# A change to a kernel

A Trainium2 kernel in Tile. Each change is traced through the code before it is run; then its result is given, and at the end why.

## The inputs

From the reference program:

~~~python
kernel_name = 'mk_decoder_postln_d4_seqx_r8_1b4884'
~~~

The reference program's inputs, by name, type and shape:

~~~text
x: float32 [128, 64, 128]
ctx_1024: float32 [128, 64, 128]
mask_BxS2_ik0: int32 [128, 64]
mask_Bx1xSxS2_bk0: bool [128, 1, 64, 64]
L0_attn_gate_w: float32 [128, 8]
L0_attn_gate_b: float32 [8]
L0_attn_w1: float32 [8, 128, 512]
L0_attn_b1: float32 [8, 512]
L0_attn_w2: float32 [8, 512, 128]
L0_attn_b2: float32 [8, 128]
L0_xattn_Wq: float32 [128, 128]
L0_xattn_bq: float32 [128]
L0_xattn_Wk: float32 [128, 128]
L0_xattn_bk: float32 [128]
L0_xattn_Wv: float32 [128, 128]
L0_xattn_bv: float32 [128]
L0_ffn_W1: float32 [512, 128]
L0_ffn_b1: float32 [512]
L0_ffn_W2: float32 [128, 512]
L0_ffn_b2: float32 [128]
L1_attn_Wq: float32 [128, 128]
L1_attn_Wk: float32 [128, 128]
L1_attn_Wv: float32 [128, 128]
L1_attn_Wo: float32 [128, 128]
L1_attn_lambda_q1: float32 [8]
L1_attn_lambda_k1: float32 [8]
L1_attn_lambda_q2: float32 [8]
L1_attn_lambda_k2: float32 [8]
L1_xattn_W_q: float32 [128, 128]
L1_xattn_W_k: float32 [128, 128]
L1_xattn_W_v: float32 [128, 128]
L1_xattn_b_v: float32 [128]
L1_xattn_W_o: float32 [128, 128]
L1_xattn_b_o: float32 [128]
L1_ffn_router_w: float32 [32, 128]
L1_ffn_router_b: float32 [32]
L1_ffn_weights1: float32 [32, 128, 32]
L1_ffn_bias1: float32 [32, 32]
L1_ffn_weights2: float32 [32, 32, 128]
L1_ffn_bias2: float32 [32, 128]
L2_attn_Wq: float32 [128, 128]
L2_attn_Wk: float32 [64, 128]
L2_attn_Wv: float32 [64, 128]
L2_attn_Wo: float32 [128, 128]
L2_attn_bo: float32 [128]
L2_xattn_q_w: float32 [128, 128]
L2_xattn_q_b: float32 [128]
L2_xattn_k_w: float32 [128, 128]
L2_xattn_k_b: float32 [128]
L2_xattn_v_w: float32 [128, 128]
L2_xattn_v_b: float32 [128]
L2_ffn_dw_kernel: float32 [128, 1, 3]
L2_ffn_dw_bias: float32 [128]
L2_ffn_pw_w: float32 [128, 128]
L2_ffn_pw_b: float32 [128]
L2_ffn_router_w: float32 [8, 128]
L2_ffn_router_b: float32 [8]
L2_ffn_expert_w: float32 [8, 128, 128]
L2_ffn_expert_b: float32 [8, 128]
L2_ffn_out_w: float32 [128, 128]
L2_ffn_out_b: float32 [128]
L2_ffn_norm_w: float32 [128]
L2_ffn_ff_down_w: float32 [32, 128]
L2_ffn_ff_down_b: float32 [32]
L2_ffn_ff_up_w: float32 [128, 32]
L2_ffn_ff_up_b: float32 [128]
L3_attn_W_qkva: float32 [384, 128]
L3_attn_gamma: float32 [128]
L3_xattn_Wq: float32 [128, 128]
L3_xattn_bq: float32 [128]
L3_xattn_Wk: float32 [128, 128]
L3_xattn_bk: float32 [128]
L3_xattn_Wv: float32 [128, 128]
L3_xattn_bv: float32 [128]
L3_xattn_Wo: float32 [128, 128]
L3_xattn_bo: float32 [128]
L3_ffn_wg: float32 [128, 8]
L3_ffn_W1: float32 [8, 128, 512]
L3_ffn_b1: float32 [8, 512]
L3_ffn_W2: float32 [8, 512, 128]
L3_ffn_b2: float32 [8, 128]
~~~

## The kernel

This version passes the check below. Parts that the changes do not touch are left out, as marked.

~~~python
import math
from contextlib import ExitStack
import numpy as np
import concourse.bass as bass
import concourse.tile as tile
from concourse import mybir
from concourse.masks import make_identity
from concourse._compat import with_exitstack
F32 = mybir.dt.float32
BF16 = mybir.dt.bfloat16
I32 = mybir.dt.int32
U8 = mybir.dt.uint8
AF = mybir.ActivationFunctionType
ALU = mybir.AluOpType
AX = mybir.AxisListType
PSUM = bass.MemoryType.PSUM
DRAM = bass.MemoryType.DRAM
P = 128
B, S, D = 128, 64, 128
NTOK = B * S
TPC = 4
CT = TPC * P
BPC = CT // S
NC = NTOK // CT
H, HD = 16, 8
FF, FK = 512, 4
E8, E32 = 8, 32
CAP = int(NTOK / E8 * 1.25) + 1
GR = 256
MOE_BATCHES = [range(0, 3), range(3, 8), range(8, 16)]
SWITCH_BATCHES = [range(0, 8), range(8, 16)]
LAMBDA_INIT = 0.8 - 0.6 * math.exp(-0.3 * 1)
LN_EPS = 1e-5
NEG = -1e30
SELBIG = float(2.0**100)
RSQRT_SEED = 1597463007.0
SPACES = {
    "wts": (8 * P, 3), "tab": (1024, 2), "h": (8 * 512, 2), "e": (2048, 2),
    "xT": (512, 2), "r": (512, 3), "qT": (512, 2), "kT": (BPC * (S + 2), 2), "o": (512, 2), "oT": (512, 2),
    "tmp": (512, 2), "t1": (320, 2), "ye": (512, 2),
}
LAYER_WEIGHTS = ["l0x", "l0f", "l1a", "l1x", "l1f", "l2a", "l2x", "l2f", "l3a", "l3x"]
def _rope_tables():
    f32 = np.float32
    inv = (1.0 / 10000.0 ** (np.arange(0, HD, 2, dtype=f32) / f32(HD))).astype(f32)
    pos = np.arange(S, dtype=f32)
    freqs = np.repeat(pos[:, None] * inv[None, :], 2, axis=-1)
    sv = ((np.arange(0, HD, 2, dtype=f32) + f32(0.4 * HD)) / f32(1.4 * HD)).astype(f32)
    power = (pos - S // 2) / f32(512.0)
    sc = (sv[None, :] ** power[:, None]).astype(f32)
    sc = np.concatenate([sc, sc], axis=-1)
    c, s = np.cos(freqs), np.sin(freqs)
    rows = [np.tile(t.T, (H, 1)) for t in (c * sc, s * sc, c * (1.0 / sc), s * (1.0 / sc))]
    return np.stack(rows, 1).astype(f32)
def _constants():
    f32 = np.float32
    p = np.arange(P)
    q, par = p % S, p // S
    k = np.arange(S)
    out = {}
    hmask = (p[:, None] // HD % 4 == np.arange(4)[None]).astype(f32)
    vm2 = (par[:, None] == np.arange(2)[None]).astype(f32)
    rev8 = np.broadcast_to(E8 - np.arange(E8), (P, E8)).astype(f32)
    rev32 = np.broadcast_to(E32 - np.arange(E32), (P, E32)).astype(f32)
    iota = np.broadcast_to(np.arange(P), (P, P)).astype(f32)
    token = (P * np.arange(NTOK // P)[None] + p[:, None]).astype(f32)
    out["small"] = np.concatenate([hmask, vm2, rev8, rev32, iota, token], 1)
    g, r = p // 32, p % 32
    at = r[:, None] + 32 * np.arange(2)[None]
    idh = (at[:, :, None] == k).astype(f32)
    keep = (k < at[:, :, None]) | ((at[:, :, None] == 0) & (k == 0))
    causal = np.where(keep, 0.0, NEG).astype(f32)
    slopes = 2.0 ** -(4 * g[:, None] + np.arange(4)[None] + 1.0)
    dist = np.abs(at[:, :, None] - k)
    alibi = -dist[:, :, None, :] * slopes[:, None, :, None]
    neg = -(r[:, None] % 16 == np.arange(16)[None]).astype(f32)
    one = (r[:, None] == np.arange(32)[None]).astype(f32)
# ... lines 78 to 91 left out
_SMALL = {}
# ... lines 93 to 96 left out
def _square(w):
    return w.reshape(P, -1, P)
def _tall(w):
    return w.reshape(-1, P, P).transpose(1, 0, 2)
_WEIGHTS = {
# ... lines 102 to 122 left out
_NBLOCKS = {"l0x": 3, "l0f": 8, "l1a": 6, "l1x": 4, "l1f": 16, "l2a": 4, "l2x": 3, "l2f": 11, "l3a": 3, "l3x": 4}
_COLS = [
# ... lines 125 to 146 left out
_ROWS = [
# ... lines 148 to 161 left out
_ROW_WIDTH = {"gateb": 8, "l1frb": 32, "l2frb": 8, "lam": 32}
def _spans(names_widths):
    at, o = {}, 0
    for n, w in names_widths:
        at[n] = (o, o + w)
        o += w
    return at, o
_COL_AT, _NCOL = _spans([(n, w) for n, w, _ in _COLS])
_ROW_AT, _NROW = _spans([(n, _ROW_WIDTH.get(n, P)) for n, _ in _ROWS])
# ... lines 171 to 188 left out
def tile_decoder(ctx: ExitStack, tc: tile.TileContext, a, out):
    nc = tc.nc
    const = ctx.enter_context(tc.tile_pool(name="const", bufs=1))
    slots = ctx.enter_context(tc.tile_pool(name="slots", bufs=1))
    space = ctx.enter_context(tc.tile_pool(name="space", bufs=2))
    sm = ctx.enter_context(tc.tile_pool(name="sm", bufs=2))
    psA = ctx.enter_context(tc.tile_pool(name="psA", bufs=5, space=PSUM))
    psB = ctx.enter_context(tc.tile_pool(name="psB", bufs=3, space=PSUM))
    dram = ctx.enter_context(tc.tile_pool(name="dram", bufs=1, space=DRAM))
    mm = nc.tensor.matmul
    V, A, G = nc.vector, nc.scalar, nc.gpsimd
# ... lines 200 to 202 left out
    def resident(name, shape, src, eng=None):
        t = const.tile(shape, F32, tag=name, name=name)
        (eng or nc.sync).dma_start(out=t, in_=src)
        return t
    def work(tag, shape=(P, 512), name=None, dt=F32):
        width, bufs = SPACES[tag]
        t = space.tile([P, width], F32, tag=tag, name=name or tag, bufs=bufs)
        n = math.prod(shape[1:])
        t = t if dt == F32 else t.bitcast(dt)
        t = t[: shape[0], :n]
        if len(shape) > 2:
            ax = "abcd"[: len(shape) - 1]
            t = t.rearrange(f"p ({' '.join(ax)}) -> p {' '.join(ax)}", **dict(zip(ax[1:], shape[2:])))
        return t
    X = [const.tile([P, TPC, D], F32, tag=f"x{c}", name=f"x{c}") for c in range(NC)]
# ... lines 218 to 221 left out
    def slot(n, shape, name):
        return slots.tile(list(shape), F32, tag=f"slot{n}", name=name)
# ... lines 224 to 227 left out
    W = {}
    def load_weights(n):
        if 0 < n < 11:
            name = LAYER_WEIGHTS[n - 1]
            parts = []
            for o in range(0, _NBLOCKS[name], 8):
                k = min(8, _NBLOCKS[name] - o)
                parts.append(work("wts", (P, k, P), f"w_{name}{o}"))
                nc.sync.dma_start(out=parts[-1], in_=a["w_" + name][:, o : o + k, :])
            W[n] = parts[0] if len(parts) == 1 else parts
    def table(name, shape, src):
        t = work("tab", shape, name)
        nc.sync.dma_start(out=t, in_=src)
        return t
    def col(n):
        return cols[:, _COL_AT[n][0] : _COL_AT[n][1]]
    def row(n):
        return rows[:, _ROW_AT[n][0] : _ROW_AT[n][1]]
    def sc(n):
        return small[:, _SMALL[n][0] : _SMALL[n][1]]
    ident = const.tile([P, P], F32, tag="ident", name="ident")
    make_identity(nc, ident)
    def bank(name):
        return psB.tile([P, 512], F32, tag="m", name=name)
    def wide(name):
        return psA.tile([P, 512], F32, tag="s", name=name)
    def transposed(src, name, bias=None, scale=None, pad=False):
        ps = bank(f"{name}_ps")
        for t in range(TPC):
            nc.tensor.transpose(ps[:, t * P : (t + 1) * P], src[:, t, :], ident)
        dst = work(name)
        if bias is not None:
            A.activation(dst, ps, AF.Identity, bias=bias)
        elif scale is not None:
            A.activation(dst, ps, AF.Identity, scale=scale)
        else:
            A.copy(dst, ps)
        return dst
    def rsqrt(v, n, name):
        y = sm.tile([P, n], F32, tag=f"rsy{n}", name=f"{name}_y")
        u = sm.tile([P, n], F32, tag=f"rsu{n}", name=f"{name}_u")
        b = sm.tile([P, n], I32, tag=f"rsb{n}", name=f"{name}_b")
        V.tensor_single_scalar(b, v.bitcast(I32), 1, ALU.logical_shift_right)
        V.tensor_scalar(y.bitcast(I32), b, -1.0, RSQRT_SEED, ALU.mult, ALU.add)
        for _ in range(3):
            V.tensor_tensor(u, y, y, ALU.mult)
            V.scalar_tensor_tensor(u, u, -0.5, v, ALU.mult, ALU.mult)
            V.scalar_tensor_tensor(y, u, 1.5, y, ALU.add, ALU.mult)
        return y
    def ln_stats(r, v):
        st = sm.tile([P, TPC, 6], F32, tag="lnst", name="lnst")
        mv = sm.tile([P, TPC, 2], F32, tag="lnmv", name="lnmv")
        for t in range(TPC):
            V.bn_stats(st[:, t, :], r[:, t, :])
        for t in range(TPC):
            V.bn_aggr(mv[:, t, :], st[:, t, :])
        V.tensor_scalar(v, mv[:, :, 1], LN_EPS, None, ALU.add)
        return mv
    def ln_apply(c, r, mv, y, store=False, on_act=False):
        if on_act:
            s = sm.tile([P, TPC], F32, tag="lns", name="lns")
            V.scalar_tensor_tensor(s, mv[:, :, 0], -1.0, y, ALU.mult, ALU.mult)
        for t in range(TPC):
            if on_act:
                A.activation(X[c][:, t, :], r[:, t, :], AF.Identity, bias=s[:, t : t + 1], scale=y[:, t : t + 1])
            else:
                G.tensor_scalar(X[c][:, t, :], r[:, t, :], mv[:, t, 0:1], y[:, t : t + 1], ALU.subtract, ALU.mult)
        if store:
            nc.sync.dma_start(out=out_v[c], in_=X[c])
    def layernorm(c, r, store=False, on_act=False):
        v = sm.tile([P, TPC], F32, tag="lnv", name="lnv")
        mv = ln_stats(r, v)
        ln_apply(c, r, mv, rsqrt(v, TPC, "ln"), store, on_act)
    def with_bias(c, name):
        xb = work("r", (P, TPC, D), "xb")
        G.tensor_tensor(xb, X[c], row(name)[:, None, :].to_broadcast([P, TPC, D]), ALU.add)
        return xb
    def add_norm(c, y, base=None):
        r = work("r", (P, TPC, D)) if base is None else base
        V.tensor_tensor(r, y.rearrange("p (t d) -> p t d", t=TPC), X[c] if base is None else base, ALU.add)
        layernorm(c, r)
    def pipelined(items, first, second):
        state = None
        for i in items:
            new = first(i)
            if state is not None:
                second(*state)
            state = (i, new)
        second(*state)
    def first_of(l, n, revn, shape, name, s=None, oh=None):
        m = sm.tile([P, 32, 1], F32, tag="fo_m", name=f"{name}_m")[:, : shape[1]]
        full = [*shape, n]
        V.tensor_reduce(m[:, :, 0], l, AX.X, ALU.max)
        if s is None:
            s = sm.tile(full, F32, tag=f"fo_s{shape[1]}_{n}", name=f"{name}_s")
            oh = sm.tile(full, F32, tag=f"fo_o{shape[1]}_{n}", name=f"{name}_o", bufs=4)
        V.tensor_tensor(s, l, m.to_broadcast(full), ALU.is_equal)
        V.tensor_tensor(s, s, sc(revn)[:, None, :].to_broadcast(full), ALU.mult)
        k = sm.tile([P, 32, 1], F32, tag="fo_k", name=f"{name}_k")[:, : shape[1]]
        V.tensor_reduce(k[:, :, 0], s, AX.X, ALU.max)
        V.tensor_tensor(oh, s, k.to_broadcast(full), ALU.is_equal)
        return oh, m
    def logits(srcT, w, n, bias, name, l=None):
        ps = bank(f"{name}_ps")
        for t in range(TPC):
            mm(ps[:, t * n : (t + 1) * n], srcT[:, t * P : (t + 1) * P], w, start=True, stop=True)
        if l is None:
            l = sm.tile([P, TPC, n], F32, tag=f"lg{n}", name=name)
        v = ps[:, : TPC * n].rearrange("p (t e) -> p t e", t=TPC)
        V.tensor_tensor(l, v, bias[:, None, :].to_broadcast([P, TPC, n]), ALU.add)
        return l
    def top2(l, name):
        full = [P, TPC, E8]
        o1, m1 = first_of(l, E8, "rev8", [P, TPC], f"{name}1")
        V.scalar_tensor_tensor(l, o1, NEG, l, ALU.mult, ALU.add)
        o2, m2 = first_of(l, E8, "rev8", [P, TPC], f"{name}2")
        d = sm.tile([P, TPC, 1], F32, tag="t2d", name=f"{name}_d")
        V.tensor_tensor(d, m1, m2, ALU.subtract)
        p = sm.tile([P, 2, TPC, 1], F32, tag="t2p", name=f"{name}_p")
        A.activation(p[:, 0], d, AF.Sigmoid)
        A.activation(p[:, 1], d, AF.Sigmoid, scale=-1.0)
        w = sm.tile(full, F32, tag="t2w", name=f"{name}_w")
        V.tensor_tensor(w, o1, p[:, 0].to_broadcast(full), ALU.mult)
        V.tensor_tensor(o2, o2, p[:, 1].to_broadcast(full), ALU.mult)
        V.tensor_tensor(w, w, o2, ALU.add)
        return w
    class Sorted:
        def __init__(s, which, top, batches, src, wg, bias, act, cap=None, store=False):
            s.which, s.top, s.batches, s.src, s.wg, s.bias, s.act, s.cap, s.store = which, top, batches, src, wg, bias, act, cap, store
            s.at, s.loaded, s.done, s.carry = {}, {}, set(), None
            s.rout = [dram.tile([s.count(b) * GR, D], F32, tag=f"{which}_rout{b}", name=f"{which}_rout{b}") for b in range(len(batches))]
            s.items = [(b, g) for b in range(len(batches)) for g in range(s.count(b))]
            s.n, s.last = 0, None
        def count(s, b):
            return (s.top * len(s.batches[b]) * CT + E8 * (GR - 1)) // GR
        def plan_steps(s, b):
            return 2 + len(s.batches[b]) * (1 + s.top)
        def plan(s, b):
            cs, K = s.batches[b], s.top
            T, G_ = len(cs) * TPC, s.count(b)
            full = [P, T, E8]
            R = [work("tab", (P, 4, T * E8), f"plan{n}") for n in range(2)]
            LG, sc_, o1, o2, ahead, ts, x, oh = (R[k // 4][:, k % 4].rearrange("p (t e) -> p t e", t=T) for k in range(8))
            for i, c in enumerate(cs):
                xT = transposed(X[c], "xT")
                ps = bank("lg_ps")
                for t in range(TPC):
                    mm(ps[:, t * E8 : (t + 1) * E8], xT[:, t * P : (t + 1) * P], col(s.wg), start=True, stop=True)
                to, l = LG[:, i * TPC : (i + 1) * TPC], ps[:, : TPC * E8].rearrange("p (t e) -> p t e", t=TPC)
                if s.bias:
                    V.tensor_tensor(to, l, row(s.bias)[:, None, :].to_broadcast([P, TPC, E8]), ALU.add)
                else:
                    V.tensor_copy(to, l)
                yield
            share = sm.tile([P, 2, 32], F32, tag=f"plw{b}", name="plw", bufs=1)[:, :K, :T]
            _, m1 = first_of(LG, E8, "rev8", [P, T], "p1", sc_, o1)
            if K == 2:
                V.scalar_tensor_tensor(LG, o1, NEG, LG, ALU.mult, ALU.add)
                _, m2 = first_of(LG, E8, "rev8", [P, T], "p2", sc_, o2)
                d = sm.tile([P, 32], F32, tag="pld", name="pld", bufs=1)[:, :T]
                V.tensor_tensor(d, m1[:, :, 0], m2[:, :, 0], ALU.subtract)
                A.activation(share[:, 0], d, AF.Sigmoid)
                A.activation(share[:, 1], d, AF.Sigmoid, scale=-1.0)
                V.tensor_tensor(oh, o1, o2, ALU.add)
            else:
                V.tensor_tensor(x, LG, m1.to_broadcast(full), ALU.subtract)
                A.activation(x, x, AF.Exp)
                V.tensor_reduce(share[:, 0], x, AX.X, ALU.add)
                V.reciprocal(share[:, 0], share[:, 0])
                oh = o1
            inn, tot = bank("in_ps"), bank("tot_ps")
            ohf = oh.rearrange("p t e -> p (t e)")
            mm(inn[:, : T * E8], sq[:, 1, :], ohf, start=True, stop=True)
            mm(tot[:, : T * E8], sq[:, 2, :], ohf, start=True, stop=True)
            yield
            V.tensor_copy(ts, tot[:, : T * E8].rearrange("p (t e) -> p t e", t=T))
            ones = x.rearrange("p t e -> p (t e)")
            V.memset(ones, 1.0)
            for e in range(E8):
                V.tensor_tensor_scan(ahead[:, :, e], ones[:, :T], ts[:, :, e], 0.0, ALU.mult, ALU.add)
            n = sm.tile([P, 3, E8], F32, tag="pln", name="pln")
            ni = sm.tile([P, E8], I32, tag="plni", name="plni")
            V.tensor_scalar(n[:, 0], ahead[:, T - 1, :], float(GR - 1), None, ALU.add)
            V.tensor_copy(ni, n[:, 0])
            V.tensor_single_scalar(ni, ni, GR.bit_length() - 1, ALU.logical_shift_right)
            V.tensor_copy(n[:, 0], ni)
            V.tensor_tensor_scan(n[:, 1], ones[:, :E8], n[:, 0], 0.0, ALU.mult, ALU.add)
            V.tensor_tensor(n[:, 2], n[:, 1], n[:, 0], ALU.subtract)
            V.tensor_scalar(n[:, 2], n[:, 2], float(GR), None, ALU.mult)
            if s.cap:
                carry = sm.tile([P, E8], F32, tag="plr", name="plr")
                if s.carry is None:
                    V.tensor_copy(carry, ahead[:, T - 1, :])
                else:
                    V.tensor_tensor(carry, ahead[:, T - 1, :], s.carry, ALU.add)
            V.tensor_tensor(ahead, ahead, ts, ALU.subtract)
            V.tensor_tensor(ahead, ahead, inn[:, : T * E8].rearrange("p (t e) -> p t e", t=T), ALU.add)
            pos = sm.tile([P, 2, 32], F32, tag="plp", name="plp", bufs=1)[:, :K, :T]
            if s.cap:
                V.tensor_tensor(sc_, o1, ahead, ALU.mult) if s.carry is None else (
                    V.tensor_tensor(sc_, ahead, s.carry[:, None, :].to_broadcast(full), ALU.add),
                    V.tensor_tensor(sc_, o1, sc_, ALU.mult),
                )
                s.carry = carry
                V.tensor_reduce(pos[:, 0], sc_, AX.X, ALU.add)
                V.tensor_scalar(pos[:, 0], pos[:, 0], float(s.cap), None, ALU.is_lt)
                V.tensor_tensor(share[:, 0], share[:, 0], pos[:, 0], ALU.mult)
            V.tensor_tensor(ahead, ahead, n[:, 2][:, None, :].to_broadcast(full), ALU.add)
            where = sm.tile([P, 2, 32], I32, tag=f"pli{b}", name="pli", bufs=1)[:, :K, :T]
            for k, o in enumerate((o1, o2)[:K]):
                V.tensor_tensor(sc_, o, ahead, ALU.mult)
                V.tensor_reduce(pos[:, k], sc_, AX.X, ALU.add)
            V.tensor_copy(where, pos)
            hl = sm.tile([P, 2, 2, 32], I32, tag="plhi", name="plhi", bufs=1)[:, :, :K, :T]
            hf = sm.tile([P, 2, 2, 32], F32, tag="plhf", name="plhf", bufs=1)[:, :, :K, :T]
            V.tensor_single_scalar(hl[:, 0], where, 7, ALU.logical_shift_right)
            V.tensor_single_scalar(hl[:, 1], where, P - 1, ALU.bitwise_and)
            V.tensor_copy(hf, hl)
            cmp = work("t1", (P, 40, E8), "plc")[:, :G_]
            V.tensor_tensor(
                cmp, n[:, 1][:, None, :].to_broadcast([P, G_, E8]), sc("iota")[:, :G_, None].to_broadcast([P, G_, E8]), ALU.is_le
            )
            gf = sm.tile([P, 40], F32, tag="plg", name="plg", bufs=1)[:, :G_]
            whose = sm.tile([P, 40], I32, tag=f"plh{b}", name="plh", bufs=1)[:, :G_]
            V.tensor_reduce(gf, cmp, AX.X, ALU.add)
            V.tensor_scalar(gf, gf, float(E8 - 1), None, ALU.min)
            V.tensor_copy(whose, gf)
            yield
            nb = 2 * G_
            tf = sm.tile([P, 80], F32, tag="pltf", name="pltf", bufs=1)[:, :nb]
            first = True
            for i in range(len(cs)):
                for k in range(K):
                    one = work("wts", (P, TPC, 2, P), "one")
                    for t in range(TPC):
                        n_ = i * TPC + t
                        V.tensor_scalar(one[:, t, 0, :], sc("iota"), hf[:, 1, k, n_ : n_ + 1], None, ALU.is_equal)
                        tok = sc("token")[:, s.first(b) + n_ : s.first(b) + n_ + 1]
                        V.tensor_scalar(one[:, t, 1, :nb], sc("iota")[:, :nb], hf[:, 0, k, n_ : n_ + 1], tok, ALU.is_equal, ALU.mult)
                    ps = bank("tok_ps")[:, :nb]
                    for t in range(TPC):
                        mm(ps, one[:, t, 0, :], one[:, t, 1, :nb], start=(t == 0), stop=(t == TPC - 1))
                    if first:
                        V.tensor_copy(tf, ps)
                    else:
                        V.tensor_tensor(tf, tf, ps, ALU.add)
                    first = False
                    if (i, k) == (len(cs) - 1, K - 1):
                        tokens = sm.tile([P, 80], I32, tag=f"plt{b}", name="plt", bufs=1)[:, :nb]
                        V.tensor_copy(tokens, tf)
                        s.at[b] = where, share, whose, tokens
                    yield
        def first(s, b):
            return s.batches[b][0] * TPC if s.src is not None and len(s.src) == 1 else 0
# ... lines 482 to 517 left out
        def output(s, n, hT):
            b, g = s.items[n]
            _, w2, v, _ = s.loaded.pop(n)
            y = bank("y")
            for i in range(2):
                for k in range(FK):
                    mm(y[:, i * P : (i + 1) * P], hT[:, k, i * P : (i + 1) * P], w2[:, k, :], start=(k == 0), stop=(k == FK - 1))
            yo = work("o", (P, 2, D), "yo")
            V.tensor_tensor(yo, y[:, :GR].rearrange("p (i d) -> p i d", i=2), v[:, FK:][:, None, :].to_broadcast([P, 2, D]), ALU.add)
            nc.sync.dma_start(out=s.rout[b][g * GR : (g + 1) * GR, :].rearrange("(i p) d -> p i d", p=P), in_=yo)
        def finish(s, b):
            where, share, _, _ = s.at[b]
            K, rows_ = s.top, s.count(b) * GR
            for i, c in enumerate(s.batches[b]):
                got = [work(tag, (P, TPC, D), "got") for tag in ("oT", "ye")[:K]]
                for t in range(TPC):
                    n = i * TPC + t
                    for k in range(K):
                        G.indirect_dma_start(
                            out=got[k][:, t, :], out_offset=None, in_=s.rout[b][:, :],
                            in_offset=bass.IndirectOffsetOnAxis(ap=where[:, k, n : n + 1], axis=0), bounds_check=rows_ - 1, oob_is_err=False,
                        )
                yield
                r = work("r", (P, TPC, D))
                for t in range(TPC):
                    n = i * TPC + t
                    V.scalar_tensor_tensor(r[:, t, :], got[0][:, t, :], share[:, 0, n : n + 1], X[c][:, t, :], ALU.mult, ALU.add)
                    if K == 2:
                        V.scalar_tensor_tensor(r[:, t, :], got[1][:, t, :], share[:, 1, n : n + 1], r[:, t, :], ALU.mult, ALU.add)
                layernorm(c, r, store=s.store, on_act=True)
                s.done.add(c)
                yield
        def all_groups(s):
            nb = len(s.batches)
            for n in range(2):
                s.fetch(n)
            for b in range(nb):
# ... lines 555 to 563 left out
                for g in range(total):
                    if s.n + 2 < len(s.items):
                        s.fetch(s.n + 2)
                    hT = s.hidden(s.n)
                    if s.last:
                        s.output(*s.last)
                    s.last = (s.n, hT)
                    s.n += 1
                    while done < -(-todo * (g + 1) * 6 // (total * 5)):
                        next(aside, None)
                        done += 1
                for _ in aside:
                    pass
            s.output(*s.last)
    moe = Sorted("l0", 2, MOE_BATCHES, [a["x"]], "gatew", "gateb", AF.Gelu_apprx_tanh)
    moe_end = moe.finish(len(MOE_BATCHES) - 1)
    def moe_top2():
        for _ in moe.plan(0):
            pass
        moe.all_groups()
    def moe_done(c):
        next(moe_end, None)
        next(moe_end, None)
        while c not in moe.done:
            next(moe_end)
    CTX = [None] * NC
    def load_context():
        for g in range(0, NC, 8):
            t = work("h", (P, 8 * TPC, D), "cin")
            for c in range(8):
                nc.sync.dma_start(out=t[:, c * TPC : (c + 1) * TPC, :], in_=c_in[g + c])
            for c in range(8):
                ps = bank("ctx_ps")
                for k in range(TPC):
                    nc.tensor.transpose(ps[:, k * P : (k + 1) * P], t[:, c * TPC + k, :], ident)
                CTX[g + c] = slot(g + c, (P, 512), f"ctx{g + c}")
                (A.copy if c % 2 else V.tensor_copy)(CTX[g + c], ps)
    def projected(w, srcT, name, bias=None):
        ps = bank(f"{name}_ps")
        mm(ps, w, srcT, start=True, stop=True)
        t = work(name)
        if bias is None:
            A.copy(t, ps)
        else:
            A.activation(t, ps, AF.Identity, bias=bias)
        return t
    def xattn_single():
        w = W[1]
        scale = 1.0 / math.sqrt(D)
        def scores(c):
# ... lines 614 to 618 left out
            s = psA.tile([P, TPC, S], F32, tag="s", name="s1_ps")
# ... lines 620 to 632 left out
            m = sm.tile([P, TPC, 1], F32, tag="m1", name="m1")
# ... lines 634 to 637 left out
            den = sm.tile([P, TPC], F32, tag="den1", name="den1")
# ... lines 639 to 661 left out
    def ffn_ternary():
        w = W[2]
        wt = work("tab", (P, 2, FK, P), "tern")
        for n in range(2):
            src = w[:, 4 * n : 4 * n + 4, :].rearrange("p k m -> p (k m)")
            t = work("tmp", (P, 512), "absw")
            s = sm.tile([P, 1], F32, tag="terns", name="terns")
# ... lines 669 to 681 left out
        def hidden(c):
            xT = transposed(X[c], "xT")
            xb = with_bias(c, "l0fb2")
            hT = work("h", (P, FK, 512), "hT")
            for k in range(0, FK, 2):
                ps = [wide("h_ps") for _ in range(2)]
                for j in range(2):
                    mm(ps[j], wt[:, 0, k + j, :], xT, start=True, stop=True)
                for j in range(2):
                    A.activation(hT[:, k + j, :], ps[j], AF.Gelu, bias=col("l0fb1")[:, k + j : k + j + 1])
            return hT, xb
        def output(c, state):
            hT, xb = state
            y = bank("y")
            for t in range(TPC):
                for k in range(FK):
                    mm(y[:, t * P : (t + 1) * P], hT[:, k, t * P : (t + 1) * P], wt[:, 1, k, :], start=(k == 0), stop=(k == FK - 1))
            add_norm(c, y, xb)
        pipelined(range(NC), hidden, output)
    half = const.tile([P, 816], BF16, tag="half", name="half")
# ... lines 702 to 705 left out
    identh = const.tile([P, P], BF16, tag="identh", name="identh")
    V.tensor_copy(identh, ident)
    VX = [const.tile([P, BPC * 8 * 34], F32, tag=f"vx{n}", name=f"vx{n}") for n in range(2)]
    def rows32(t, g):
        return t[32 * g : 32 * g + 32]
    def mha(prepare, wv, finish, mask=None, diff=False):
# ... lines 712 to 715 left out
        vxs = [v[:, : BPC * 8 * wide_v].rearrange("p (b n w) -> p b n w", b=BPC, n=8) for v in VX]
        for v in vxs:
            G.memset(v, 0.0)
            for i in range(2):
                G.tensor_copy(v[:, :, :, 2 * dh + i], sc("vm2")[:, i : i + 1, None].to_broadcast([P, BPC, 8]))
        def expanded(x, n, eb):
            for h in range(4):
                mine = sc("hmask")[:, h : h + 1]
                dst = eb[:, n, h, :]
                if h < 2:
                    A.activation(dst, x, AF.Identity, scale=mine)
                else:
                    (G if h == 2 else V).tensor_scalar(dst, x, mine, None, ALU.mult)
        def load(c):
            st[c] = {}
            st[c]["steps"] = prepare(c, st[c])
        def project(c):
            s = st[c]
            s["eb"] = work("h", (P, 2, 4, 512), "eb")
            for n in range(2):
                x = s["steps"](n)
                s["qk"[n]] = x
                expanded(x, n, s["eb"])
        def project_v(c):
            src, vx = st[c]["src"], vxs[c % 2]
            per = dh * 8
            ps = [bank("v_ps") for _ in range(BPC * per // 512)]
            nb = 512 // per
            for b in range(BPC):
                for i in range(2):
                    w = wv if diff else wv.rearrange("p (n i d) -> p i n d", n=8, i=2)[:, i]
                    mm(
                        ps[b // nb][i * S : (i + 1) * S, b % nb * per : (b % nb + 1) * per],
                        src[:, b * S : (b + 1) * S], w, start=True, stop=True,
                    )
            for n, v in enumerate(ps):
                for i in range(2):
                    q = slice(i * S, (i + 1) * S)
                    A.copy(
                        vx[q, n * nb : (n + 1) * nb, :, i * dh : (i + 1) * dh],
                        v[q].rearrange("p (b n d) -> p b n d", b=nb, n=8),
                    )
        def scores(c, hf):
            s = st[c]
            if hf == 0:
                s["m"] = sm.tile([P, 4, TPC, 4], F32, tag="m64", name="m64")
            ps = [wide(f"s{g}_ps") for g in range(4)]
            more = mask is not None
            for u in range(2):
                for j in range(2):
                    b = slice((4 * hf + 2 * u + j) * S, (4 * hf + 2 * u + j + 1) * S)
                    for g in range(4):
                        mm(
                            ps[g][j * S : (j + 1) * S, u * 256 : (u + 1) * 256].rearrange("p (h k) -> p h k", h=4),
                            rows32(s["q"], g)[:, b], rows32(s["eb"], g)[:, 1, :, b],
                            start=(u == 0), stop=(u == 1 and not more), skip_group_check=True,
                        )
            if more:
                mask(c, hf, ps, None)
            for g in range(4):
                V.tensor_reduce(
                    s["m"][:, g, 2 * hf : 2 * hf + 2, :].rearrange("p t h -> p (t h)"),
                    ps[g].rearrange("p (n k) -> p n k", k=S), AX.X, ALU.max,
                )
        def split_maxima(c):
            s = st[c]
            m = s["m"].rearrange("p g t h -> p g (t h)")
            hl = s["hl"] = sm.tile([P, 4, 2, 16], BF16, tag="hl", name="hl")
            V.tensor_copy(hl[:, :, 0, :], m)
            V.tensor_tensor(hl[:, :, 1, :], m, hl[:, :, 0, :], ALU.subtract)
        def maxima(c):
            s = st[c]
            ps = bank("mT_ps").bitcast(BF16)[:, :P]
            nc.tensor.transpose(ps, s["hl"].rearrange("p g n t -> p (g n t)"), identh)
            s["mT"] = sm.tile([P, P], BF16, tag="mT", name="mT")
            V.tensor_copy(s["mT"], ps)
        def weights(c, hf):
            s = st[c]
            ps = [wide(f"t{g}_ps") for g in range(4)]
            for u in range(2):
                for j in range(2):
                    b = slice((4 * hf + 2 * u + j) * S, (4 * hf + 2 * u + j + 1) * S)
                    for i in range(2):
                        for g in range(4):
                            mm(
                                ps[g][i * S : (i + 1) * S].rearrange("p (u a j q) -> p u a j q", u=2, a=2, j=2)[:, u, :, j, :],
                                rows32(s["k"], g)[:, b], rows32(s["eb"], g)[:, 0, i::2, b],
                                start=(u == 0 and j == 0), stop=False, skip_group_check=True,
                            )
            if mask is not None:
                mask(c, hf, None, ps)
            for u in range(2):
                for a_ in range(2):
                    for i in range(2):
                        n = 4 * (2 * hf + u) + 2 * a_ + i
                        for g in range(4):
                            mm(
                                ps[g][i * S : (i + 1) * S, (2 * u + a_) * P : (2 * u + a_ + 1) * P],
                                rows32(half, g)[:, 768 + n : 769 + n].to_broadcast([32, S]), rows32(s["mT"], g),
                                start=False, stop=(u == 1 and a_ == 1), skip_group_check=True,
                            )
            e = work("e", (P, 4, 512))
            for g in range(4):
                A.activation(e[:, g, :], ps[g], AF.Exp, scale=scale)
            s["e"] = s.get("e", []) + [e]
        def values(c, hf):
            s = st[c]
            if hf == 0:
                s["o"] = work("o", (P, TPC, D))
                s["tmp"] = work("ye", (P, 2, 8, 2, 16), "dtmp") if diff else None
            e, o, vx = s["e"][hf], s["o"], vxs[c % 2]
            ev = e.rearrange("p g (u a j q) -> p g u a j q", u=2, a=2, j=2)
            n_t = 1 if diff else 2
            for u0 in range(0, 2, n_t):
                ps = bank("av_ps")
                av = ps[:, : n_t * 8 * wide_v].rearrange("p (n w) -> p n w", w=wide_v)
                for u in range(u0, u0 + n_t):
                    for n in range(8):
                        for j in range(2):
                            mm(
                                av[j * S : (j + 1) * S, 8 * (u - u0) + n, :], ev[:, n // 2, u, n % 2, j, :],
                                vx[:, 2 * (2 * hf + u) + j, n, :], start=True, stop=True,
                            )
                rc = sm.tile([P, 8 * n_t, 2], F32, tag=f"rc{n_t}", name="rc")
                V.reciprocal(rc, av[:, :, 2 * dh :])
                src = av[:, :, : 2 * dh].rearrange("p n (i d) -> p n i d", i=2)
                t = 2 * hf + u0
                if diff:
                    V.tensor_scalar(rc[:, :, 1], rc[:, :, 1], nlam, None, ALU.mult)
                    d = s["tmp"][:, u0]
                    V.tensor_tensor(d, src, rc[:, :, :, None].to_broadcast([P, 8, 2, dh]), ALU.mult)
                    G.tensor_tensor(o[:, t, :].rearrange("p (n d) -> p n d", n=8), d[:, :, 0, :], d[:, :, 1, :], ALU.add)
                else:
                    dst = o[:, t : t + 2, :].rearrange("p t (n i d) -> p (t n) i d", n=8, i=2)
                    V.tensor_tensor(dst, src, rc[:, :, :, None].to_broadcast([P, 16, 2, dh]), ALU.mult)
        nlam = lam_neg() if diff else None
        on = range(NC)
        for c in range(-2, NC + 1):
            last = finish(c - 1, st[c - 1]) if c - 1 in on else iter(())
            if c in on:
                weights(c, 0)
            if c + 2 in on:
                load(c + 2)
            if c - 1 in on:
                values(c - 1, 1)
            if c + 1 in on:
                scores(c + 1, 0)
            next(last, None)
            if c + 1 in on:
                project_v(c + 1)
            if c in on:
                weights(c, 1)
                values(c, 0)
            if c + 1 in on:
                scores(c + 1, 1)
                split_maxima(c + 1)
            if c + 2 in on:
                project(c + 2)
            next(last, None)
            if c + 1 in on:
                maxima(c + 1)
            for _ in last:
                pass
            st.pop(c - 1, None)
    def out_projected(c, o, wo, bv=None, base=None, after=None):
        oT = transposed(o, "oT", bias=bv)
        xb = base() if base else None
        yield
        y = bank("y")
        for t in range(TPC):
            mm(y[:, t * P : (t + 1) * P], oT[:, t * P : (t + 1) * P], wo, start=True, stop=True)
        yield
        add_norm(c, y, xb)
        if after:
            after(c)
    def lam_neg():
        t = sm.tile([P, 2, HD], F32, tag="lamt", name="lamt")
        s = const.tile([P, 2], F32, tag="lams", name="lams")
        l = row("lam").rearrange("p (s n d) -> p s n d", s=2, n=2)
        V.tensor_tensor(t, l[:, 0], l[:, 1], ALU.mult)
        V.tensor_reduce(s, t, AX.X, ALU.add)
        A.activation(s, s, AF.Exp)
        n = const.tile([P, 1], F32, tag="nlam", name="nlam")
        V.tensor_tensor(n, s[:, 1:2], s[:, 0:1], ALU.subtract)
        V.tensor_scalar(n, n, -LAMBDA_INIT, None, ALU.add)
        return n
    def attn_diff():
        w = W[3]
        ps = bank("rot_ps")
        rot = work("tab", (P, 2, P), "wrot")
        for n in range(2):
            mm(ps[:, n * P : (n + 1) * P], w[:, 4 + n, :], sq[:, 0, :], start=True, stop=True)
        V.tensor_copy(rot, ps[:, : 2 * P].rearrange("p (n m) -> p n m", n=2))
        def rotated(xT, n):
            name = "qk"[n] + "T"
            full = [P, BPC, S]
            t = []
            for k, wk in enumerate((w[:, n, :], rot[:, n, :])):
                ps = bank(f"{name}_ps{k}")
                mm(ps, wk, xT, start=True, stop=True)
                d = work("tmp" if k else name, full, f"{name}{k}")
                V.tensor_tensor(d, ps.rearrange("p (b s) -> p b s", b=BPC), rope[:, 2 * n + k, None, :].to_broadcast(full), ALU.mult)
                t.append(d)
            G.tensor_tensor(t[0], t[0], t[1], ALU.add)
            return t[0].rearrange("p b s -> p (b s)")
        def prepare(c, s):
            xT = s["src"] = transposed(X[c], "xT")
            return lambda n: rotated(xT, n)
        def finish(c, s_):
            o = s_["o"]
            s = work("tmp", (P, TPC, D), "sq")
            V.tensor_tensor(s, o, o, ALU.mult)
            ms = sm.tile([P, TPC * 8], F32, tag="ms32", name="ms32")
            V.tensor_reduce(ms, s.rearrange("p t (h d) -> p (t h) d", h=8), AX.X, ALU.add)
            V.tensor_scalar(ms, ms, 1.0 / 16, 1e-5, ALU.mult, ALU.add)
            y = rsqrt(ms, TPC * 8, "rms")
            V.tensor_scalar(y, y, 1.0 - LAMBDA_INIT, None, ALU.mult)
            ov = o.rearrange("p t (h d) -> p (t h) d", h=8)
            V.tensor_tensor(ov, ov, y[:, :, None].to_broadcast([P, TPC * 8, 16]), ALU.mult)
            yield from out_projected(c, o, w[:, 3, :])
        mha(prepare, w[:, 2, :], finish, diff=True)
    def cross(w, bq, bk):
        def prepare(c, s):
            xT = transposed(X[c], "xT")
            s["src"] = CTX[c]
            return lambda n: (
                projected(w[:, 1, :], CTX[c], "kT", None if bk is None else col(bk)) if n
                else projected(w[:, 0, :], xT, "qT", None if bq is None else col(bq))
            )
        return prepare
    def everywhere(keys, other=False):
        def add(c, hf, s, t):
            for h in range(2):
                rows = idh[:, h, :]
                for x in range(2):
                    for g in range(4):
                        q = slice(x * S, (x + 1) * S)
                        if s:
                            k = rows32(keys, g)[:, h]
                            if not other:
                                mm(s[g][q], rows32(rows, g), k.to_broadcast([32, 8, S]), start=False, stop=(h == 1), skip_group_check=True)
                            else:
                                for u in range(2):
                                    mm(s[g][q, u * 256 : (u + 1) * 256], rows32(rows, g), k.rearrange("p h k -> p (h k)"), start=False, stop=(h == 1), skip_group_check=True)
                        elif not other:
                            mm(t[g][q], rows32(keys, g)[:, h, 0, :], rows32(rows, g)[:, None, :].to_broadcast([32, 8, S]), start=False, stop=False, skip_group_check=True)
                        else:
                            for u in range(2):
                                k = rows32(keys, g)[:, h, x::2, None, :].to_broadcast([32, 2, 2, S])
                                mm(t[g][q, u * 256 : (u + 1) * 256], rows32(rows, g), k, start=False, stop=False, skip_group_check=True)
        return add
    def xattn_causal():
        w = W[4]
        mha(
            cross(w, None, None), w[:, 2, :],
            lambda c, s: out_projected(c, s["o"], w[:, 3, :], bv=col("l1xbv"), base=lambda: with_bias(c, "l1xbo")),
            mask=everywhere(half[:, 128:256].rearrange("p (n h k) -> p n h k", n=2, h=1)),
        )
    def attn_alibi():
        w = W[6]
        def prepare(c, s):
            xT = s["src"] = transposed(X[c], "xT")
            return lambda n: projected(w[:, n, :], xT, "qk"[n] + "T")
        mha(
            prepare, w[:, 2, :],
            lambda c, s: out_projected(c, s["o"], w[:, 3, :], base=lambda: with_bias(c, "l2abo")),
            mask=everywhere(half[:, 256:768].rearrange("p (n h k) -> p n h k", n=2, h=4), other=True),
        )
    def xattn_padded():
        pi = work("tab", (P, 4, S), "padi", I32)
        for g in range(4):
            nc.sync.dma_start(out=pi[32 * g : 32 * g + 32], in_=a["kpad"].rearrange("(n r) k -> r n k", n=4))
        pad = work("t1", (P, 4, S), "padb", BF16)
        V.tensor_scalar(pad, pi, 0.0, NEG, ALU.is_gt, ALU.mult)
        one = work("tab", (P, 32, S // 2), "oneb").bitcast(BF16).rearrange("p a b -> p (a b)").rearrange("p (r k) -> p r k", r=32)
        V.tensor_copy(one, half[:, 784:816, None].to_broadcast([P, 32, S]))
        def mask(c, hf, s, t):
            for u in range(2):
                for j in range(2):
                    b = BPC * c + 4 * hf + 2 * u + j
                    if s:
                        for g in range(4):
                            mm(
                                s[g][j * S : (j + 1) * S, u * 256 : (u + 1) * 256],
                                rows32(one, g)[:, b % 32, :], rows32(pad, g)[:, b // 32, None, :].to_broadcast([32, 4, S]),
                                start=False, stop=(u == 1), skip_group_check=True,
                            )
                        continue
                    for i in range(2):
                        for g in range(4):
                            mm(
                                t[g][i * S : (i + 1) * S].rearrange("p (u a j q) -> p u a j q", u=2, a=2, j=2)[:, u, :, j, :],
                                rows32(pad, g)[:, b // 32, :], rows32(one, g)[:, b % 32, None, :].to_broadcast([32, 2, S]),
                                start=False, stop=False, skip_group_check=True,
                            )
        def finish(c, s):
            r = with_bias(c, "l2xbv")
            G.tensor_tensor(r, s["o"], r, ALU.add)
            yield
            layernorm(c, r)
        mha(cross(W[7], "l2xbq", "l2xbk"), W[7][:, 2, :], finish, mask=mask)
    def xattn_masked():
        w = W[10]
        rows_of = a["amask"].rearrange("(c b n r) k -> c r b n k", b=BPC, n=2, r=32)
        store = {}
        begin = cross(w, "l3xbq", "l3xbk")
        def prepare(c, s):
            m = work("t1", (P, BPC, 2, S // 4), "mu").bitcast(U8).rearrange("p b n k -> p (b n k)").rearrange("p (b n k) -> p b n k", b=BPC, n=2)
            for g in range(4):
                nc.sync.dma_start(out=m[32 * g : 32 * g + 32], in_=rows_of[c])
            then = begin(c, s)
            def step(n):
                if n == 0:
                    f = work("ye", (P, BPC, 2, S // 2), "mf").bitcast(BF16).rearrange("p b n k -> p (b n k)")
                    f = store[c] = f.rearrange("p (b n k) -> p b n k", b=BPC, n=2)
                    V.tensor_scalar(f, m, 0.0, NEG, ALU.is_equal, ALU.mult)
                return then(n)
            return step
        def mask(c, hf, s, t):
            f = store[c]
            for h in range(2):
                for u in range(2):
                    for j in range(2):
                        b = 4 * hf + 2 * u + j
                        if s:
                            for g in range(4):
                                mm(
                                    s[g][j * S : (j + 1) * S, u * 256 : (u + 1) * 256],
                                    rows32(idh, g)[:, h, :], rows32(f, g)[:, b, h, None, :].to_broadcast([32, 4, S]),
                                    start=False, stop=(h == 1 and u == 1), skip_group_check=True,
                                )
                            continue
                        for i in range(2):
                            for g in range(4):
                                mm(
                                    t[g][i * S : (i + 1) * S].rearrange("p (u a j q) -> p u a j q", u=2, a=2, j=2)[:, u, :, j, :],
                                    rows32(f, g)[:, b, h, :], rows32(idh, g)[:, h, None, :].to_broadcast([32, 2, S]),
                                    start=False, stop=False, skip_group_check=True,
                                )
        mha(
            prepare, w[:, 2, :],
            lambda c, s: out_projected(c, s["o"], w[:, 3, :], bv=col("l3xbv"), base=lambda: with_bias(c, "l3xbo"), after=kept),
            mask=mask,
        )
    def ffn_routed():
        w = W[5]
        sel = work("tab", (P, 2, P), "selh", BF16)
        self32 = work("tmp", (P, 2, P), "sel32")
        nc.sync.dma_start(out=self32, in_=a["c_sel"])
        V.tensor_copy(sel, self32)
        b2 = work("tab", (P, D), "l1fb2")
        nc.sync.dma_start(out=b2[:E32], in_=a["l1b2"])
        st = {}
        def choose(c):
            xT = transposed(X[c], "xT")
            full = (P, TPC, E32)
            l = logits(xT, col("l1fr"), E32, row("l1frb"), "lg32", work("t1", full, "lg32"))
            oh, _ = first_of(l, E32, "rev32", [P, TPC], "rt", work("tmp", full, "rt_s"), work("o", full, "rt_o"))
            o = work("oT", (P, TPC, 4, E32), "oh4")
            V.tensor_copy(o, oh[:, :, None, :].to_broadcast([P, TPC, 4, E32]))
            st[c] = xT, o
        def spread(c):
            xT, o = st[c]
            ps = bank("oh_ps")
            for t in range(TPC):
                nc.tensor.transpose(ps[:, t * P : (t + 1) * P], o[:, t].rearrange("p g e -> p (g e)"), ident)
            ohT = work("qT", name="ohT")
            A.copy(ohT, ps)
            ohm = work("kT", name="ohm", dt=BF16)
            V.tensor_scalar(ohm, ps, -1.0, None, ALU.add)
            st[c] = xT, ohT, ohm
        def hidden(c):
            xT, _, ohm = st[c]
            hT = work("h", (P, 8, 512), "hT8")
# ... lines 1090 to 1099 left out
        def output(c, hT):
            ohT = st.pop(c)[1]
            y = bank("y")
            for t in range(TPC):
                q = slice(t * P, (t + 1) * P)
                for k in range(8):
                    mm(y[:, q], hT[:, k, q], w[1][:, k, :], start=(k == 0), stop=False)
                mm(y[:, q], ohT[:E32, q], b2[:E32], start=False, stop=True)
            r = work("r", (P, TPC, D))
            rf = r.rearrange("p t d -> p (t d)")
            V.scalar_tensor_tensor(rf, y, 0.0, X[c].rearrange("p t d -> p (t d)"), ALU.max, ALU.add)
            layernorm(c, r)
# ... lines 1112 to 1120 left out
    def ffn_conv():
# ... lines 1122 to 1148 left out
        def expert(ce):
            c, e = ce
            if e == 0:
                begin(c)
            ps = wide("ye_ps")
            mm(ps, w[(1 + e) // 8][:, (1 + e) % 8, :], st[c][0], start=True, stop=True)
            ye = work("ye")
            A.activation(ye, ps, AF.Silu, bias=col("l2fbe")[:, e : e + 1])
            return ye
        def combine(ce, ye):
            c, e = ce
            _, acc, rw = st[c]
            z = bank("z")
            for t in range(TPC):
                q = slice(t * P, (t + 1) * P)
                mm(z[:, q], ye[:, q], w[1][:, 1, :], start=True, stop=True)
            for t in range(TPC):
                V.scalar_tensor_tensor(acc[:, t, :], z[:, t * P : (t + 1) * P], rw[:, t, e : e + 1], acc[:, t, :], ALU.mult, ALU.add)
            if e == E8 - 1:
                end(c)
        def end(c):
# ... lines 1170 to 1172 left out
            ms = sm.tile([P, TPC], F32, tag="ms4", name="ms4")
# ... lines 1174 to 1191 left out
    def attn_scan():
        w = W[9]
        xs, hs, rs = {}, {}, {}
        def project(c):
            xT = transposed(xs.pop(c), "xT", scale=col("gamma"))
            q = bank("q_ps")
            mm(q, w[:, 0, :], xT, start=True, stop=True)
            ps = [wide("kva_ps") for _ in range(2)]
            for k in range(2):
                mm(ps[1 - k], w[:, 2 - k, :], xT, start=True, stop=True)
            g = work("qT", name="gate")
            A.activation(g, ps[1], AF.Sigmoid)
            G.memset(g.rearrange("p (b s) -> p b s", b=BPC)[:, :, 0:1], 0.0)
            h = hs[c] = work("kT", name="scan")
            V.tensor_tensor_scan(h, g, ps[0], 0.0, ALU.mult, ALU.add)
            V.tensor_tensor(h, h, q, ALU.mult)
        def recalled(c):
            h = hs.pop(c)
            y = bank("y")
            for t in range(TPC):
                q = slice(t * P, (t + 1) * P)
                nc.tensor.transpose(y[:, q], h[:, q], ident)
            r = rs[c] = work("r", (P, TPC, D))
            V.tensor_tensor(r, y.rearrange("p (t d) -> p t d", t=TPC), X[c], ALU.add)
        def squares(c):
            s = xs[c] = work("tmp", (P, TPC, D), "sq")
            A.activation(s, X[c], AF.Square)
        squares(0)
        for i in range(NC + 3):
            v = sm.tile([P, 2, TPC], F32, tag="lnv2", name="lnv2")
# ... lines 1222 to 1246 left out
    XD = [dram.tile([len(cs) * CT, D], F32, tag=f"xd{b}", name=f"xd{b}") for b, cs in enumerate(SWITCH_BATCHES)]
    switch = Sorted("l3", 1, SWITCH_BATCHES, XD, "wg", None, AF.Gelu, cap=CAP, store=True)
    switch_begin = switch.plan(0)
    def kept(c):
        for b, cs in enumerate(SWITCH_BATCHES):
            if c in cs:
                dst = XD[b][(c - cs[0]) * CT : (c - cs[0] + 1) * CT, :].rearrange("(t p) d -> p t d", p=P)
                nc.sync.dma_start(out=dst, in_=X[c])
        if c > SWITCH_BATCHES[0][-1]:
            for _ in range(3):
                next(switch_begin, None)
    def ffn_switch():
        for _ in switch_begin:
            pass
        switch.all_groups()
        for _ in switch.finish(len(SWITCH_BATCHES) - 1):
            pass
    steps = [
        moe_top2, xattn_single, ffn_ternary, attn_diff, xattn_causal, ffn_routed,
# ... lines 1266 to 1272 left out
def kernel(**inputs):
    import concourse.bacc as bacc
    from concourse.bass_utils import run_bass_kernel_spmd as run
    nc = bacc.Bacc("TRN2", target_bir_lowering=False, num_devices=1)
    arrays = {f"in_{n}_dram": v for n, v in _laid_out(inputs).items()}
    aps = {
        n[3:-5]: nc.dram_tensor(n, v.shape, mybir.dt.from_np(v.dtype), kind="ExternalInput").ap() for n, v in arrays.items()
    }
    out = nc.dram_tensor("out_0_dram", (NTOK, D), F32, kind="ExternalOutput").ap()
# ... lines 1282 to 1286 left out
~~~

## The check

Each version is built for the chip and then run in the instruction-level simulator with its race detector on. The run must end, and the outputs must be finite and agree with the reference within bounds. A version can fail by a data race, a semaphore race, a deadlock, NaN or inf, wrong values, a read of memory that it has not written, or a refusal by the build. The simulator fills memory that was never written with NaN and refuses most reads of bytes that still belong to an earlier tile. Tile gives a tile its slot at its first write; tiles of one tag take their slots in the order in which the code first writes them, while other ready work may be reordered; a deadlock over slots is found when the kernel is built.

## Change 1, to the kernel above

~~~diff
--- before.py
+++ after.py
@@ -1,5 +1,5 @@
 import math
-from contextlib import ExitStack
+from contextlib import ExitStack, nullcontext
 import numpy as np
 import concourse.bass as bass
 import concourse.tile as tile
@@ -788,7 +788,7 @@
             ps = bank("mT_ps").bitcast(BF16)[:, :P]
             nc.tensor.transpose(ps, s["hl"].rearrange("p g n t -> p (g n t)"), identh)
             s["mT"] = sm.tile([P, P], BF16, tag="mT", name="mT")
-            V.tensor_copy(s["mT"], ps)
+            return V.tensor_copy(s["mT"], ps).ins
         def weights(c, hf):
             s = st[c]
             ps = [wide(f"t{g}_ps") for g in range(4)]
@@ -872,10 +872,9 @@
             if c + 2 in on:
                 project(c + 2)
             next(last, None)
-            if c + 1 in on:
-                maxima(c + 1)
-            for _ in last:
-                pass
+            with tc.issue_after(maxima(c + 1)) if c + 1 in on else nullcontext():
+                for _ in last:
+                    pass
             st.pop(c - 1, None)
     def out_projected(c, o, wo, bv=None, base=None, after=None):
         oT = transposed(o, "oT", bias=bv)
@@ -1011,6 +1010,7 @@
         def finish(c, s):
             r = with_bias(c, "l2xbv")
             G.tensor_tensor(r, s["o"], r, ALU.add)
+            yield
             yield
             layernorm(c, r)
         mha(cross(W[7], "l2xbq", "l2xbk"), W[7][:, 2, :], finish, mask=mask)
~~~

### Trace

1. The hunks in order.
- Import: adds `nullcontext`; no buffer.
- `maxima`: returns the `.ins` of `V.tensor_copy(s["mT"], ps)`; tags "mT" (sm, 2 slots) and "m" (psB, 3 banks).
- `mha` loop: the drain of `last` moves inside `tc.issue_after(maxima(c + 1))`; adds NoSync edges on VectorE.
- `xattn_padded.finish`: a second `yield` before `layernorm(c, r)`; tags "r" (3 slots), "lnv", "lnst", "lnmv", "rsy4", "rsu4", "rsb4", and `X[c]`.

2. The `with` expression parses as `tc.issue_after(maxima(c + 1)) if c + 1 in on else nullcontext()`. With NC = 8192 // 512 = 16, c runs -2..16. At c = -2, -1 is not in `on`: `nullcontext`. At c = -1, `maxima(0)` runs and `last` is `iter(())`, so no edge. At c = 7, `maxima(8)` runs, then the tail of `finish(6)`. At c = 14, `maxima(15)` is the last call. At c = 15 and 16, `nullcontext` wraps the tails of `finish(14)` and `finish(15)`. `maxima` is called for 0..15, at the same trace position as before.

3. Can the new edges form a dependency cycle? Each edge points from a VectorE instruction traced inside the block to the `mT` copy traced before it, so all edges point backward in trace order. The copy needs `ps` from the transpose of `s["hl"]`, written by `split_maxima(c + 1)` from `scores(c + 1, ...)`. None of these reads `X[c - 1]` or `r` of chunk c - 1, so the copy needs nothing from the tail.

4. Can the copy wait on a slot that the tail frees? `mT(c + 1)` takes the slot of `mT(c - 1)`, last read in `weights(c - 1, 1)` on trip c - 1. For c = 7: `mT(8)` follows `mT(6)`, read on trip 6. That release precedes the tail.

5. The PSUM side. In `out_projected`, `y = bank("y")` is written at the second `next(last, None)`, and read by `add_norm` in the tail, which now queues behind the copy. Tag "m" first writes on trip c end with `y`, then `mT_ps`. `mT_ps` needs one free bank of 3 while `y` holds one. The earlier tiles include `qT_ps`/`kT_ps` of `project(c + 2)` and `av_ps`, whose readers (`A.copy`, `A.activation`, `V.tensor_tensor`, `V.reciprocal`) are traced before `maxima`. Of their destinations, "qT", "kT", "tmp" and "o" are freed by readers outside this trip's tail. Peak held for the chain: `y` plus `mT_ps`, 2 of 3 banks.

6. The tail of `xattn_masked` includes `after=kept`, which from c - 1 = 8 advances `switch_begin` three steps. Its VectorE instructions also gain the edge. They allocate "xT", "m", "tab", "wts" and "t1" tiles in an unchanged trace order, and none feeds `hl(c + 1)` or `mT_ps`, which were traced earlier.

7. The second `yield`. Before: first `next` traces `with_bias` and `G.tensor_tensor(r, s["o"], r, ALU.add)`, second `next` traces `layernorm`. After: the second `next` traces nothing and `for _ in last` traces `layernorm(c - 1, r)`. That loop runs under both context managers, so all 16 chunks, 15 at c = 16 included, are normalised. The only work that changes sides is `maxima(c + 1)`, which shares no tile with `layernorm`.

8. Who reads or writes `X[c - 1]` around the move? `with_bias` reads it at the first `next`, before `G.tensor_scalar(X[c][:, t, :], r[:, t, :], ...)` overwrites it. `load(c + 2)` reads `X[c + 2]`, another tile. The next layer is traced after `mha` returns, so it sees the normalised value; Tile orders these accesses by tile history.

9. Lifetime of `r`: one "r" tile per trip in `xattn_padded`, written at the first `next`, last read in the same trip's tail. With 3 slots, `r(6)` is released on trip 7 before `r(9)` needs its slot. `st.pop(c - 1, None)` follows the block, and `s["o"]` was read at the first `next`.

10. VectorE neighbours: the copy is now followed by `V.bn_stats` or by `add_norm`'s `V.tensor_tensor`. The latter reads bank `y`, the copy reads `mT_ps`; two live tiles hold different banks. No instruction, operand, semaphore or allocation is added or removed. The body of `issue_after` and the attribute `.ins` are not printed; the use matches the described form, an instruction handed in and edges added on its engine only.

11. Weighing: steps 3 to 6 found no cycle, steps 7 to 9 no changed value or stale read. The riskiest new constraint is `add_norm` holding `y` while waiting for the `mT` copy; `psB = ... bufs=3` closes it. The remaining risk is a build refusal over the form of `.ins`. The version should pass.

Verdict before the run: it passes the check (chance of passing: 90 in 100).

### Result

The version deadlocked.

~~~text
DeadlockException: Deadlock detected!
Tile xb_53241 (needed by I-53242, InstTensorTensor from kernel.py::303) is waiting for a slot of tag 'r' of pool 'space' (bufs=3); all of that tag's slots are held by xb_51484, xb_52123, xb_52719.
Tile mT_ps_51762 (needed by I-51763, InstMatmult from kernel.py::789) is waiting for a slot of tag 'm' of pool 'psB' (bufs=3); all of that tag's slots are held by in_ps_51231, tot_ps_51232, y_51757.
Tile t1_ps_52145 (needed by I-52149, InstMatmult from kernel.py::800) is waiting for a slot of tag 's' of pool 'psA' (bufs=5); all of that tag's slots are held by t0_ps_51874, t0_ps_52144, t1_ps_51875, t2_ps_51876, t3_ps_51877.
If the tiles on a line above must be live at the same time, raise bufs= for their tag or give some of them another tag.
  line 1282, in kernel: with tile.TileContext(nc) as tc:
~~~

## Trying a fix

The `mT_ps` line of the message is the root: `in_ps_51231`, `tot_ps_51232` and `y_51757` hold the 3 banks of tag "m". `Sorted.plan` writes `inn` and `tot` in its ninth step, and `kept` takes three steps per chunk from chunk 8, so they are written in `kept(10)`, on trip 11. Their readers follow the `yield`, in `kept(11)`, in the tail of trip 12. There `y` waits for `add_norm`. `with tc.issue_after(maxima(c + 1))` puts all these VectorE readers behind the `mT` copy, which needs a fourth bank. Before the change `add_norm` could free `y` first. The "s" and "r" lines are later work stalled behind this. A repair can free `inn` and `tot` within the step that writes them. Moving that `yield` past their last read does so, keeps the new order and the count in `plan_steps`, and needs no ninth PSUM bank.

~~~diff
--- before.py
+++ after.py
@@ -400,5 +400,4 @@
             mm(inn[:, : T * E8], sq[:, 1, :], ohf, start=True, stop=True)
             mm(tot[:, : T * E8], sq[:, 2, :], ohf, start=True, stop=True)
-            yield
             V.tensor_copy(ts, tot[:, : T * E8].rearrange("p (t e) -> p t e", t=T))
             ones = x.rearrange("p t e -> p (t e)")
@@ -423,4 +422,5 @@
             V.tensor_tensor(ahead, ahead, ts, ALU.subtract)
             V.tensor_tensor(ahead, ahead, inn[:, : T * E8].rearrange("p (t e) -> p t e", t=T), ALU.add)
+            yield
             pos = sm.tile([P, 2, 32], F32, tag="plp", name="plp", bufs=1)[:, :K, :T]
             if s.cap:
~~~

After the patch no bank of `plan` lives across a `yield`, so on trip 12 only `y` waits on the `mT` copy and `mT_ps` finds a bank. The instructions and values stay the same, and no tile is added. `R` and the "pln" tile already cross later steps, and "plr" has 2 slots. The yield count is unchanged for `all_groups`. The remaining risk is another slot cycle that the first one hid; the printed tags show none. Chance of passing: 90 in 100.

The patched version passed the check.

The run confirms that this deadlock is gone and no other is left; the patched version was not run on a chip. The patch cures the fault and keeps the change whole. It gives up the `yield` between the two matmuls and their readers. The forecast's "already cross later steps" is false for "pln": before the patch `n` was written and last read between two yields; now it crosses one.

## Why change 1 failed

The rule comes from the message and the code: a slot frees only after its tile's readers run, so a reader ordered behind an instruction that needs a slot of that tag never runs when no other slot of the tag can come free. The original kernel also carries `inn` and `tot` over the `yield`. Without the edge, `add_norm` and the readers in `plan` could be ordered before the `mT` copy, and a bank came free.

On a chip. The build stops while the instructions are being ordered, so no program exists and nothing reaches a chip.

The trace in hindsight. Step 5 went wrong: "Peak held for the chain: `y` plus `mT_ps`, 2 of 3 banks." It counted only banks opened on the same trip and assumed that none was carried over from the previous tail. Its claim that a trip's first writes of "m" end with `y`, then `mT_ps`, is also false in `xattn_masked` on trips 9 to 14, where `kept` opens banks of `plan` after them.

Step 6 reached `kept` and listed "m", but closed on "none feeds `hl(c + 1)` or `mT_ps`". That tests data dependence, not who holds a bank. Counting the yields of `plan` would have shown two banks carried into trip 12: 4 tiles for 3 banks, all from printed lines.

Step 11 named the right constraint, `y` held behind the copy, but "`psB = ... bufs=3` closes it" is false. Step 3's "needs nothing from the tail" holds for data only; the copy needs a bank that the tail frees. The patched version makes step 5's count true on trip 12.

To carry over. When `tc.issue_after` puts a block behind an instruction, list every tile first written before the block whose last reader is in it on the instruction's engine, or depends, there or later, on the instruction or on such a block instruction, including tiles that a generator wrote before an earlier `yield`; tiles first written inside the block take their slots after the instruction's own. Add the tiles that the instruction itself needs, and compare the count per tag with `bufs`.
